# Vector-engine ordering of the batch-preparation pieces in both attention phases, with a reordered piece list in the first

A Trainium2 kernel in raw Bass, reviewed for correctness before it was run.

## The reference

~~~python
import numpy as np
import jax
import jax.numpy as jnp
def _softmax(x, axis=-1):
    return jax.nn.softmax(x, axis=axis)
def _gelu(x):
    return jax.nn.gelu(x, approximate=True)
def _silu(x):
    return jax.nn.silu(x)
def _sigmoid(x):
    return jax.nn.sigmoid(x)
def _layernorm(x, axis=-1, eps=1e-05):
    m = jnp.mean(x, axis=axis, keepdims=True)
    v = jnp.var(x, axis=axis, keepdims=True)
    return (x - m) / jnp.sqrt(v + eps)
def _scatter_add(tgt, idx, src, axis=0):
    return tgt.at[idx].add(src)
def _segment_sum(src, seg, n):
    return jax.ops.segment_sum(src, seg, n)
kernel_name = 'mk_xattn_ffn_d2_seqx_r8_6bc5bf'
def setup_inputs(seed: int=0):
    np.random.seed(seed)
    _w = jnp.asarray
    def _rec_inputs():
        import jax
        import jax.numpy as jnp
        _rk = jax.random.key(seed)
        x = 0.0002417 + 0.9998 * jax.random.normal(jax.random.fold_in(_rk, 1), (16, 56, 128), jnp.float32)
        _lenS = 56 - jax.random.randint(jax.random.fold_in(_rk, 7), (16,), 0, max(1, 56 // 4) + 1, jnp.int32)
        _lenS2 = 1500 - jax.random.randint(jax.random.fold_in(_rk, 8), (16,), 0, max(1, 1500 // 4) + 1, jnp.int32)
        _ctx_1024P = jax.random.normal(jax.random.fold_in(_rk, 11), (16, 16, 128), jnp.float32)
        _ctx_1024c = jax.random.dirichlet(jax.random.fold_in(_rk, 511), 0.3 * jnp.ones((16,), jnp.float32), (16, 1500))
        _ctx_1024t = jnp.einsum('bsk,bkd->bsd', _ctx_1024c, _ctx_1024P)
        _ctx_1024t = _ctx_1024t * jax.lax.rsqrt(jnp.mean(jnp.square(_ctx_1024t)) + 1e-12) * 0.953939
        ctx_1024 = 7.22013e-05 + 1.00017 * (_ctx_1024t + 0.3 * jax.random.normal(jax.random.fold_in(_rk, 611), (16, 1500, 128), jnp.float32))
        return (x, ctx_1024)
    x, ctx_1024 = _rec_inputs()
    def _L0_xattn_setup():
        import jax, jax.numpy as jnp
        import numpy as np
        EMBED = 128
        HEADS = 16
        HEAD_DIM = EMBED // HEADS
        key = jax.random.key(seed)
        ks = jax.random.split(key, 8)
        N, S = (4, 256)
        inp = {'values': jax.random.normal(ks[0], (N, S, EMBED), dtype=jnp.float32), 'keys': jax.random.normal(ks[1], (N, S, EMBED), dtype=jnp.float32), 'queries': jax.random.normal(ks[2], (N, S, EMBED), dtype=jnp.float32), 'W_v': jax.random.normal(ks[3], (EMBED, EMBED), dtype=jnp.float32) / np.sqrt(EMBED), 'W_k': jax.random.normal(ks[4], (EMBED, EMBED), dtype=jnp.float32) / np.sqrt(EMBED), 'W_q': jax.random.normal(ks[5], (EMBED, EMBED), dtype=jnp.float32) / np.sqrt(EMBED), 'W_o': jax.random.normal(ks[6], (EMBED, EMBED), dtype=jnp.float32) / np.sqrt(EMBED), 'b_o': jax.random.normal(ks[7], (EMBED,), dtype=jnp.float32) * 0.01}
        return inp
    _L0_xattn_all = _L0_xattn_setup()
    _L0_xattn_in = {k: v for k, v in _L0_xattn_all.items() if k in ('W_v', 'W_k', 'W_q', 'W_o', 'b_o')}
    del _L0_xattn_all
    def _L0_ffn_setup():
        import jax, jax.numpy as jnp
        import numpy as np
        BEST_K = 2
        def _expert(xf, w1, w3, w2):
            return jax.nn.silu(xf @ w1) * (xf @ w3) @ w2
        key = jax.random.key(seed)
        ks = jax.random.split(key, 9)
        E, S_sh, D, H = (8, 2, 128, 64)
        B, S = (2, 256)
        w = lambda k, shape: jax.random.normal(k, shape, dtype=jnp.float32) * 0.02
        return {'x': jax.random.normal(ks[0], (B, S, D), dtype=jnp.float32), 'router_w': w(ks[1], (D, E)), 'router_b': jnp.zeros((E,), dtype=jnp.float32), 'routed_w1': w(ks[2], (E, D, H)), 'routed_w3': w(ks[3], (E, D, H)), 'routed_w2': w(ks[4], (E, H, D)), 'shared_w1': w(ks[5], (S_sh, D, H)), 'shared_w3': w(ks[6], (S_sh, D, H)), 'shared_w2': w(ks[7], (S_sh, H, D))}
    _L0_ffn_all = _L0_ffn_setup()
    _L0_ffn_in = {k: v for k, v in _L0_ffn_all.items() if k in ('router_w', 'router_b', 'routed_w1', 'routed_w3', 'routed_w2', 'shared_w1', 'shared_w3', 'shared_w2')}
    del _L0_ffn_all
    def _L1_xattn_setup():
        import jax, jax.numpy as jnp
        import numpy as np
        EPS = 1e-05
        def layer_norm(x, g, b):
            mu = jnp.mean(x, axis=-1, keepdims=True)
            var = jnp.var(x, axis=-1, keepdims=True)
            return (x - mu) * jax.lax.rsqrt(var + EPS) * g + b
        key = jax.random.key(seed)
        ks = jax.random.split(key, 8)
        dim, heads, dim_head = (128, 16, 64)
        inner = heads * dim_head
        b, n, m = (8, 512, 64)
        s = dim ** (-0.5)
        return {'x': jax.random.normal(ks[0], (b, n, dim), jnp.float32), 'latents': jax.random.normal(ks[1], (b, m, dim), jnp.float32), 'ln_m_g': jnp.ones((dim,), jnp.float32), 'ln_m_b': jnp.zeros((dim,), jnp.float32), 'ln_l_g': jnp.ones((dim,), jnp.float32), 'ln_l_b': jnp.zeros((dim,), jnp.float32), 'Wq': jax.random.normal(ks[2], (dim, inner), jnp.float32) * s, 'Wkv': jax.random.normal(ks[3], (dim, 2 * inner), jnp.float32) * s, 'Wout': jax.random.normal(ks[4], (inner, dim), jnp.float32) * s}
    _L1_xattn_all = _L1_xattn_setup()
    _L1_xattn_in = {k: v for k, v in _L1_xattn_all.items() if k in ('ln_m_g', 'ln_m_b', 'ln_l_g', 'ln_l_b', 'Wq', 'Wkv', 'Wout')}
    del _L1_xattn_all
    def _L1_ffn_setup():
        import jax, jax.numpy as jnp
        import numpy as np
        B, S, H, E, K, I = (4, 256, 128, 8, 2, 512)
        GATE_EPS = 1e-06
        LN_EPS = 1e-05
        key = jax.random.key(seed)
        k0, k1, k2, k3 = jax.random.split(key, 4)
        x = jax.random.normal(k0, (B, S, H), jnp.float32)
        gate_w = jax.random.normal(k1, (E, H), jnp.float32) * np.float32(np.sqrt(2.0 / (H + E)))
        expert_bias = jnp.zeros((E,), jnp.float32)
        w_up = jax.random.normal(k2, (E, I, H), jnp.float32) * np.float32(np.sqrt(2.0 / (H + I)))
        w_down = jax.random.normal(k3, (E, H, I), jnp.float32) * np.float32(np.sqrt(2.0 / (H + I)))
        return {'x': x, 'gate_w': gate_w, 'expert_bias': expert_bias, 'w_up': w_up, 'w_down': w_down}
    _L1_ffn_all = _L1_ffn_setup()
    _L1_ffn_in = {k: v for k, v in _L1_ffn_all.items() if k in ('gate_w', 'expert_bias', 'w_up', 'w_down')}
    del _L1_ffn_all
    return {'x': x, 'ctx_1024': ctx_1024, 'L0_xattn_W_v': _L0_xattn_in['W_v'], 'L0_xattn_W_k': _L0_xattn_in['W_k'], 'L0_xattn_W_q': _L0_xattn_in['W_q'], 'L0_xattn_W_o': _L0_xattn_in['W_o'], 'L0_xattn_b_o': _L0_xattn_in['b_o'], 'L0_ffn_router_w': _L0_ffn_in['router_w'], 'L0_ffn_router_b': _L0_ffn_in['router_b'], 'L0_ffn_routed_w1': _L0_ffn_in['routed_w1'], 'L0_ffn_routed_w3': _L0_ffn_in['routed_w3'], 'L0_ffn_routed_w2': _L0_ffn_in['routed_w2'], 'L0_ffn_shared_w1': _L0_ffn_in['shared_w1'], 'L0_ffn_shared_w3': _L0_ffn_in['shared_w3'], 'L0_ffn_shared_w2': _L0_ffn_in['shared_w2'], 'L1_xattn_ln_m_g': _L1_xattn_in['ln_m_g'], 'L1_xattn_ln_m_b': _L1_xattn_in['ln_m_b'], 'L1_xattn_ln_l_g': _L1_xattn_in['ln_l_g'], 'L1_xattn_ln_l_b': _L1_xattn_in['ln_l_b'], 'L1_xattn_Wq': _L1_xattn_in['Wq'], 'L1_xattn_Wkv': _L1_xattn_in['Wkv'], 'L1_xattn_Wout': _L1_xattn_in['Wout'], 'L1_ffn_gate_w': _L1_ffn_in['gate_w'], 'L1_ffn_expert_bias': _L1_ffn_in['expert_bias'], 'L1_ffn_w_up': _L1_ffn_in['w_up'], 'L1_ffn_w_down': _L1_ffn_in['w_down']}
def reference(x, ctx_1024, L0_xattn_W_v, L0_xattn_W_k, L0_xattn_W_q, L0_xattn_W_o, L0_xattn_b_o, L0_ffn_router_w, L0_ffn_router_b, L0_ffn_routed_w1, L0_ffn_routed_w3, L0_ffn_routed_w2, L0_ffn_shared_w1, L0_ffn_shared_w3, L0_ffn_shared_w2, L1_xattn_ln_m_g, L1_xattn_ln_m_b, L1_xattn_ln_l_g, L1_xattn_ln_l_b, L1_xattn_Wq, L1_xattn_Wkv, L1_xattn_Wout, L1_ffn_gate_w, L1_ffn_expert_bias, L1_ffn_w_up, L1_ffn_w_down):
    import jax
    import jax.numpy as jnp
    def _L0_xattn_ref(values, keys, queries, W_v, W_k, W_q, W_o, b_o):
        import jax, jax.numpy as jnp
        import numpy as np
        EMBED = 128
        HEADS = 16
        HEAD_DIM = EMBED // HEADS
        N, q_len, _ = queries.shape
        v = (values @ W_v).reshape(N, -1, HEADS, HEAD_DIM)
        k = (keys @ W_k).reshape(N, -1, HEADS, HEAD_DIM)
        q = (queries @ W_q).reshape(N, -1, HEADS, HEAD_DIM)
        energy = jnp.einsum('nqhd,nkhd->nhqk', q, k) / jnp.sqrt(jnp.float32(EMBED))
        attn = jax.nn.softmax(energy, axis=-1)
        out = jnp.einsum('nhqk,nkhd->nqhd', attn, v).reshape(N, q_len, EMBED)
        return out @ W_o + b_o
    def _L0_ffn_ref(x, router_w, router_b, routed_w1, routed_w3, routed_w2, shared_w1, shared_w3, shared_w2):
        import jax, jax.numpy as jnp
        import numpy as np
        BEST_K = 2
        def _expert(xf, w1, w3, w2):
            return jax.nn.silu(xf @ w1) * (xf @ w3) @ w2
        B, S, D = x.shape
        T = B * S
        xf = x.reshape(T, D)
        logits = xf @ router_w + router_b
        topk_vals, topk_idx = jax.lax.top_k(logits, BEST_K)
        sparse = jnp.full_like(logits, -jnp.inf)
        sparse = sparse.at[jnp.arange(T)[:, None], topk_idx].set(topk_vals)
        gates = jax.nn.softmax(sparse, axis=-1)
        routed = jax.vmap(_expert, in_axes=(None, 0, 0, 0))(xf, routed_w1, routed_w3, routed_w2)
        routed_out = jnp.einsum('etd,te->td', routed, gates)
        shared_out = jax.vmap(_expert, in_axes=(None, 0, 0, 0))(xf, shared_w1, shared_w3, shared_w2).sum(axis=0)
        return (routed_out + shared_out).reshape(B, S, D)
    def _L1_xattn_ref(x, latents, ln_m_g, ln_m_b, ln_l_g, ln_l_b, Wq, Wkv, Wout):
        import jax, jax.numpy as jnp
        import numpy as np
        EPS = 1e-05
        def layer_norm(x, g, b):
            mu = jnp.mean(x, axis=-1, keepdims=True)
            var = jnp.var(x, axis=-1, keepdims=True)
            return (x - mu) * jax.lax.rsqrt(var + EPS) * g + b
        heads, dim_head = (16, 64)
        scale = dim_head ** (-0.5)
        x = layer_norm(x, ln_m_g, ln_m_b)
        lat = layer_norm(latents, ln_l_g, ln_l_b)
        b, m, _ = lat.shape
        q = lat @ Wq
        kv_input = jnp.concatenate([x, lat], axis=1)
        kv = kv_input @ Wkv
        k, v = jnp.split(kv, 2, axis=-1)
        def split_heads(t):
            return t.reshape(t.shape[0], t.shape[1], heads, dim_head).transpose(0, 2, 1, 3)
        q, k, v = (split_heads(q), split_heads(k), split_heads(v))
        dots = jnp.einsum('bhid,bhjd->bhij', q, k) * scale
        attn = jax.nn.softmax(dots, axis=-1)
        out = jnp.einsum('bhij,bhjd->bhid', attn, v)
        out = out.transpose(0, 2, 1, 3).reshape(b, m, heads * dim_head)
        return out @ Wout
    def _L1_ffn_ref(x, gate_w, expert_bias, w_up, w_down):
        import jax, jax.numpy as jnp
        import numpy as np
        B, S, H, E, K, I = (4, 256, 128, 8, 2, 512)
        GATE_EPS = 1e-06
        LN_EPS = 1e-05
        logits = jnp.einsum('bsh,eh->bse', x, gate_w) + expert_bias
        weights = jax.nn.softmax(logits, axis=-1)
        top_w, top_i = jax.lax.top_k(weights, K)
        top_w = top_w / (jnp.sum(top_w, axis=-1, keepdims=True) + GATE_EPS)
        sparse_w = jnp.sum(jax.nn.one_hot(top_i, E, dtype=weights.dtype) * top_w[..., None], axis=-2)
        out = jnp.zeros_like(x)
        for e in range(E):
            h = jax.nn.gelu(jnp.einsum('bsh,ih->bsi', x, w_up[e]), approximate=False)
            y = jnp.einsum('bsi,hi->bsh', h, w_down[e])
            out = out + sparse_w[..., e:e + 1] * y
        mu = jnp.mean(out, axis=-1, keepdims=True)
        var = jnp.mean(jnp.square(out - mu), axis=-1, keepdims=True)
        out = (out - mu) * jax.lax.rsqrt(var + LN_EPS)
        return out + x
    x = x + _L0_xattn_ref(ctx_1024, ctx_1024, _layernorm(x, axis=-1), L0_xattn_W_v, L0_xattn_W_k, L0_xattn_W_q, L0_xattn_W_o, L0_xattn_b_o)
    x = x + _L0_ffn_ref(_layernorm(x, axis=-1), L0_ffn_router_w, L0_ffn_router_b, L0_ffn_routed_w1, L0_ffn_routed_w3, L0_ffn_routed_w2, L0_ffn_shared_w1, L0_ffn_shared_w3, L0_ffn_shared_w2)
    x = x + _L1_xattn_ref(ctx_1024, _layernorm(x, axis=-1), L1_xattn_ln_m_g, L1_xattn_ln_m_b, L1_xattn_ln_l_g, L1_xattn_ln_l_b, L1_xattn_Wq, L1_xattn_Wkv, L1_xattn_Wout)
    x = x + _L1_ffn_ref(_layernorm(x, axis=-1), L1_ffn_gate_w, L1_ffn_expert_bias, L1_ffn_w_up, L1_ffn_w_down)
    return x
_drawn_inputs = setup_inputs
def setup_inputs(seed=0):
    import zlib
    import numpy as np
    out = dict(_drawn_inputs(seed))
    spreads = {'L0_ffn_router_b': (0.0, 0.8),
     'L1_xattn_ln_m_g': (1.0, 0.2),
     'L1_xattn_ln_m_b': (0.0, 0.1),
     'L1_xattn_ln_l_g': (1.0, 0.2),
     'L1_xattn_ln_l_b': (0.0, 0.1),
     'L1_ffn_expert_bias': (0.0, 0.1)}
    factors = {'L0_xattn_b_o': 3.204,
     'L0_ffn_router_w': 5.128,
     'L0_ffn_routed_w1': 8.0,
     'L0_ffn_routed_w3': 8.0,
     'L0_ffn_routed_w2': 6.46,
     'L0_ffn_shared_w1': 3.686,
     'L0_ffn_shared_w3': 3.543,
     'L0_ffn_shared_w2': 2.893}
    for name, (base, spread) in spreads.items():
        noise = np.random.default_rng([zlib.crc32(name.encode()), seed]).standard_normal(out[name].shape)
        drawn = base * np.exp(spread * noise) if base else spread * noise
        out[name] = jnp.asarray(drawn.astype(out[name].dtype))
    for name, factor in factors.items():
        out[name] = (out[name] * factor).astype(out[name].dtype)
    return out
~~~

## The kernel before

This version passed the check below.

Parts that the change does not touch are left out, as marked.

~~~python
from contextlib import ExitStack
import concourse.bass as bass
from concourse import mybir
F32 = mybir.dt.float32
F32R = mybir.dt.float32r
BF16 = mybir.dt.bfloat16
U32 = mybir.dt.uint32
ALU = mybir.AluOpType
ACT = mybir.ActivationFunctionType
AX = mybir.AxisListType
B, NQ, D = 16, 56, 128
NCTX = 1500
KT, KP = 12, 125
HEADS = 16
NTOK = B * NQ
TT = NTOK // 128
HALF = NTOK // 2
HQ = HEADS * NQ
PAIR = 2 * NQ
NJ = HEADS // 2
CH = 500
NC = NCTX // CH
HD0, HD1 = 8, 64
GQ = 4 * NQ
VW = 4 * HD0 + 1
VPARTS = 2 * 4 * HD0 + 1
VPAD = 66
MT = HQ // 128
E0, HID0 = 8, 64
E1, I1 = 8, 512
LN_EPS = 1e-5
GATE_EPS = 1e-6
LAG = 2
PB = LAG + 1
SPLIT = (1, 3)
CONSTS = 128 + 4 + 2 + 8 + HEADS + VW
def at_least(eng, sem, count):
    if isinstance(count, int) and count <= 0:
        return
    eng.wait_ge(sem, count)
# ... lines 41 to 57 left out
class StepRing:
    def __init__(self, banks, names, fin, second, full, free):
        self.banks, self.full, self.free = banks, full, free
        self.names, self.ends, self.second = names, fin, second
    def counts(self, name):
        k, bank = self.names.index(name), name in self.second
# ... lines 64 to 69 left out
    def prep(self, name, b):
        P, F, p, f = self.counts(name)
        ends = 0 if isinstance(b, int) and b < 2 else F * (b - 2) + f
        return self.place(name, P * b + p + ends)
    def fin(self, name, b):
        P, F, p, f = self.counts(name)
        prepared = P * B if isinstance(b, int) and b > B - 3 else P * (b + 2) + p
        return self.place(name, prepared + F * b + f)
def woven(heavy, light, n):
    out = []
    for k, h in enumerate(heavy):
        out += [h] + light[n * k:n * k + n]
    return out + light[n * len(heavy):]
def batch_loop(eng, chain, step):
    step(0, 0)
    before = chain.n
    step(1, 1)
    start, stride = chain.n, 2 * (chain.n - before)
    with eng.Fori(1, B // 2 - 1) as i:
        chain.n, chain.offset = start, (i - 1) * stride
        step(2 * i, 0)
        step(2 * i + 1, 1)
    chain.n, chain.offset = start + (B // 2 - 2) * stride, 0
    step(B - 2, 0)
    step(B - 1, 1)
def spread(groups, pieces, weight):
    out, total, n = [], sum(weight(p) for p in pieces), len(groups)
    done, k = 0, 0
    for p in pieces:
        done += weight(p)
        while k < n and (k + 1) * total <= done * n:
            out += groups[k]
            k += 1
        out.append(p)
    return out + sum(groups[k:], [])
def weight(piece):
    kind, name = piece
    if name == ("row", 0):
        return 2
    return {"k": 1.5, "T": 1.5, "q": 1.5}.get(name[0], 1)
def build(nc, A, out):
    x_tok = A["x"].rearrange("b q d -> (b q) d").rearrange("(t p) d -> p t d", p=128)
    out_tok = out.rearrange("b q d -> (b q) d").rearrange("(t p) d -> p t d", p=128)
    ctx_rows = A["ctx_1024"].rearrange("b (p t) d -> b p t d", p=KP)
    with ExitStack() as outer:
        def tensor(stack, name, shape, dt=F32):
            return stack.enter_context(nc.sbuf_tensor(name, shape, dt))
        def sem(name):
            return outer.enter_context(nc.semaphore(name))
        def sems(name, n):
            return [sem(f"{name}{i}") for i in range(n)]
        ps = outer.enter_context(nc.psum_tensor("ps", [128, 8, 512], F32))
        cst = tensor(outer, "cst", [128, CONSTS])
        ident = cst[:, 0:128]
        group_mask = cst[:, 128:132]
        pair_mask = cst[:, 132:134]
        iota8 = cst[:, 134:142]
        head_mask = cst[:, 142:142 + HEADS]
        fold = cst[:, 142 + HEADS:CONSTS]
        ident_bf = tensor(outer, "ident_bf", [128, 128], BF16)
        x_nat = tensor(outer, "x_nat", [128, TT, D])
        h_nat = tensor(outer, "h_nat", [128, TT, D])
        hT = tensor(outer, "hT", [128, NTOK])
        stats = tensor(outer, "stats", [128, TT, 6])
        mv = tensor(outer, "mv", [128, TT, 2])
        rstd = tensor(outer, "rstd", [128, TT])
        ctx_mv = tensor(outer, "ctx_mv", [KP, B * KT, 2])
        with ExitStack() as l0:
            wq0 = tensor(l0, "wq0", [128, 128])
# ... lines 139 to 163 left out
def row_tiles(k):
    return range(0, 3) if k == 0 else range(2 * k + 1, 2 * k + 3)
def split_tiles(t):
    return sum(1 for i in range(t) if i % 4 in SPLIT)
def row_columns(k):
    return slice(128 * row_tiles(k).start, 128 * row_tiles(k).stop)
def transposed_tiles(h):
    return range(0, 4) if h == 0 else range(4, TT)
def phase_queries(nc, A, sem, sems, ps, T):
    cst, ident, ident_bf, x_nat, h_nat, hT, q_parts = (
# ... lines 174 to 178 left out
    wq3 = T["l0"].enter_context(nc.sbuf_tensor("wq3", [128, 4, 3, 32], F32))
# ... lines 180 to 238 left out
def phase_attention0(nc, A, sem, sems, ps, T, ctx_rows):
    ident, ident_bf, q_parts, AT0, ctx_mv = (T[k] for k in "ident ident_bf q_parts AT0 ctx_mv".split())
    SCALE = 1.0 / float(D) ** 0.5
    STACK = 12 * 16
    with ExitStack() as st:
        def sb(name, shape, dt=F32):
            return st.enter_context(nc.sbuf_tensor(name, shape, dt))
        ctx = [sb(f"a_ctx{s}", [KP, KT, D]) for s in range(2)]
        ctxT = sb("a_ctxT", [128, NCTX])
        k_hi = sb("a_k_hi", [128, NCTX], F32R)
        k_lo = sb("a_k_lo", [128, NCTX], F32R)
        k_bf = sb("a_k_bf", [128, NCTX], BF16)
        k_parts = [sb(f"a_k_parts{s}", [97, 4, NCTX], F32R) for s in range(2)]
        vals = [[sb(f"a_vals{s}{c}", [KP, KT // 4, 4, VPAD], F32R if c in SPLIT else F32) for c in range(4)]
                for s in range(2)]
        q_rows = [sb(f"a_q_rows{s}", [97, 4, 4, NQ], F32R) for s in range(2)]
        q_bf = sb("a_q_bf", [128, HQ], BF16)
        qT = T["qT"]
        mx = sb("a_mx", [128, MT, NC])
        negm = sb("a_negm", [128, MT], BF16)
        P = [sb(f"a_P{k}", [KP, 4, GQ]) for k in range(PB)]
        P_hi = [sb(f"a_P_hi{k}", [KP, 4, GQ], F32R) for k in range(PB)]
        P_lo = [sb(f"a_P_lo{k}", [KP, 4, GQ], F32R) for k in range(PB)]
        c_st = sb("a_c_st", [KP, KT, 6])
        c_mv = sb("a_c_mv", [KP, KT, 2])
        rden = sb("a_rden", [PAIR, NJ])
        o_T = sb("a_o_T", [VPARTS, HQ])
        o_sel = sb("a_o_sel", [PAIR, 4, 2, HD0])
        o_nat = sb("a_o_nat", [PAIR, 2 * NJ, HD0])
        ctx_in, k_stacked = sems("a_ctx_in", 2), sems("a_k_stacked", 2)
        ctx_measured = sem("a_ctx_measured")
        sp_turn = sem("a_sp_turn")
        aux_full, aux_free = sems("a_aux_full", 2), sems("a_aux_free", 2)
        k_bf_ready, q_ready, negm_ready, const_ready = (sem("a_" + n) for n in
                                                        "k_bf_ready q_ready negm_ready const_ready".split())
        s_full, exp_done = sems("a_s_full", 2), sems("a_exp_done", 2)
        lo_ready, v_hi_ready, pv_done, o_ready, o_free = (sem("a_" + n) for n in "lo_ready v_hi_ready pv_done o_ready o_free".split())
        own_v = sem("a_own_v")
        fin = [("o_nat",), ("oT",)]
        maxima = [("max", c, j) for c in range(NC) for j in range(MT)]
        rows = [("row", k) for k in range(3)]
        aux_names = [("o_nat",), ("ctxT", 0), ("k", 0), ("ctxT", 1), ("oT",)] \
            + woven([("k", 1), ("ctxT", 2), ("k", 2)] + [("v", c) for c in range(4)], maxima, 3) + rows
        names = [n for n in aux_names if n not in fin]
        aux = StepRing([6, 7], aux_names, fin, maxima + [("ctxT", 0), ("ctxT", 1), ("row", 1)], aux_full, aux_free)
        ring = aux.prep
        def order(b):
            first, last = isinstance(b, int) and b == 0, isinstance(b, int) and b == B - 1
            groups = []
            for t in range(KT):
                groups.append([("scores", t)])
                if t:
                    groups[-1].append(("part", t - 1))
                elif not first:
                    groups[-1].append(("late part", KT - 1))
                if t >= LAG:
                    groups += [[("weigh", (t - LAG, h))] for h in range(2)]
                elif not first:
                    groups += [[("late", (t + KT - LAG, h))] for h in range(2)]
            if not first:
                groups[3 * LAG - 1].append(("copy", None))
            rest = [("fin" if n in fin else "prepare", n) for n in aux_names if not (first if n in fin else last)]
            return sum(groups[:3 * LAG + 1], []) + spread(groups[3 * LAG + 1:-2], rest, weight) + sum(groups[-2:], [])
        with nc.Block() as block:
            @block.sync
            def _(sp):
                def load(b, s):
                    if not (isinstance(b, int) and b < 2):
                        bank, full, free, u = ring(("ctxT", NC - 1), b - 2)
                        sp.wait_ge(free, u + 1)
                        sp.sem_inc(sp_turn, 1)
                        sp.wait_ge(ctx_measured, b - 1)
                    sp.dma_start(ctx[s][:], ctx_rows[b]).then_inc(ctx_in[s], 16)
                def stack(b, s):
                    if not (isinstance(b, int) and b < 2):
                        sp.wait_ge(pv_done, KT * (b - 1))
                        sp.sem_inc(sp_turn, 1)
                    bank, full, free, u = ring(("k", NC - 1), b)
                    sp.wait_ge(free, u + 1)
                    for g in range(4):
                        for r, part in enumerate((k_hi, k_hi, k_lo)):
                            sp.dma_start(k_parts[s][32 * r:32 * r + 32, g, :].bitcast(F32),
                                         part[32 * g:32 * g + 32, :].bitcast(F32)).then_inc(k_stacked[s], 16)
                load(0, 0)
                load(1, 1)
# ... lines 324 to 333 left out
            def _(pool):
                for s in range(2):
                    for c in range(4):
                        if c not in SPLIT:
                            nc.gpsimd.memset(vals[s][c][:, :, :, 4 * HD0:VPARTS - 1], 0.0)
                        ones = vals[s][c][:, :, :, VPARTS - 1:]
                        nc.gpsimd.memset(ones.bitcast(F32) if c in SPLIT else ones, 1.0)
                nc.gpsimd.memset(o_nat[:, NJ:, :], 0.0).then_inc(const_ready, 1)
                def step(b, s):
                    at_least(pool, negm_ready, b)
# ... lines 344 to 359 left out
            def _(v):
                chain = Chain(v, own_v)
                def prepare(b, s, name):
                    kind, c = name[0:2]
                    bank, full, free, u = ring(name, b)
                    if kind == "ctxT":
                        if c == 0:
                            v.wait_ge(ctx_in[s], 8 * (b - s) + 16)
# ... lines 368 to 390 left out
                    elif kind == "max":
                        v.wait_ge(full, u + 1)
                        nc.vector.tensor_reduce(mx[:, name[2], c:c + 1], ps[:, bank, 0:CH], AX.X, ALU.max).then_inc(free, 1)
                        if name == ("max", NC - 1, MT - 1):
                            v.wait_ge(free, u + 1)
                            nc.vector.tensor_reduce(negm[:], mx[:], AX.X, ALU.max, negate=True).then_inc(negm_ready, 1)
                    else:
                        v.wait_ge(full, u + 1)
                        cols = row_columns(c)
                        nc.vector.tensor_copy(q_rows[s][96:97].rearrange("p g h q -> p (g h q)")[:, cols],
                                              ps[96:97, bank, 0:cols.stop - cols.start]).then_inc(free, 1)
                def finish(b, s):
                    bank, full, free, u = aux.fin(("o_nat",), b)
                    v.wait_ge(full, u + 1)
                    o = ps[0:PAIR, bank, 0:NJ * VW].rearrange("p (g a w) -> p g a w", g=4, a=2)
                    for a in range(2):
                        nc.vector.tensor_scalar(o_sel[:, :, a, :], o[:, :, a, 16 * a:16 * a + 8],
                                                T["pair_mask"][0:PAIR, 0:1], None, ALU.mult)
                    chain.link(nc.vector.reciprocal(rden[:].rearrange("p (g a) -> p g a", g=4), o[:, :, :, VW - 1]))
                    for a in range(2):
                        last = nc.vector.scalar_tensor_tensor(o_sel[:, :, a, :], o[:, :, a, 16 * a + 8:16 * a + 16],
                                                              T["pair_mask"][0:PAIR, 1:2], o_sel[:, :, a, :], ALU.mult, ALU.add)
                    last.then_inc(free, 1)
                    v.wait_ge(free, u + 1)
                    nc.vector.tensor_tensor(o_nat[:, 0:NJ, :], o_sel[:].rearrange("p g a d -> p (g a) d"),
                                            rden[:].unsqueeze(2).broadcast_to((PAIR, NJ, HD0)), ALU.mult).then_inc(o_ready, 1)
                def part(b, t):
                    if t % 4 not in SPLIT:
                        return
                    v.wait_ge(exp_done[t % 2], KT // 2 * b + t // 2 + 1)
                    nc.vector.tensor_tensor(P_lo[t % PB][:], P[t % PB][:], P_hi[t % PB][:].bitcast(F32),
                                            ALU.subtract).then_inc(lo_ready, 1)
                def step(b, s):
                    for kind, what in order(b):
                        if kind == "part":
                            part(b, what)
                        elif kind == "late part":
                            part(b - 1, what)
                        elif kind == "fin":
                            if what == ("o_nat",):
                                finish(b - 1, 1 - s)
                        elif kind == "prepare":
                            prepare(b + 1, 1 - s, what)
                for s in range(2):
                    nc.vector.memset(k_parts[s][96:97].bitcast(F32), 1.0).then_inc(const_ready, 1)
                for n in names:
                    prepare(0, 0, n)
                batch_loop(v, chain, step)
                part(B - 1, KT - 1)
                finish(B - 1, 1)
            @block.scalar
            def _(act):
                def prepare(b, s, name):
                    kind = name[0]
                    if kind not in ("ctxT", "k", "v"):
                        return
                    c = name[1]
                    bank, full, free, u = ring(name, b)
                    act.wait_ge(full, u + 1)
                    cols = slice(c * CH, (c + 1) * CH)
                    if kind == "ctxT":
                        nc.scalar.activation(ctxT[:, cols], ps[:, bank, 0:CH], ACT.Copy).then_inc(free, 1)
                    elif kind == "k":
                        if c == 0 and not (isinstance(b, int) and b == 0):
                            act.wait_ge(k_stacked[1 - s], STACK // 2 * (b - 2 + s) + STACK)
                        nc.scalar.activation(k_hi[:, cols], ps[:, bank, 0:CH], ACT.Copy)
                        nc.scalar.activation(k_bf[:, cols], ps[:, bank, 0:CH], ACT.Copy).then_inc(k_bf_ready, 1)
                    else:
                        nc.scalar.activation(
                            vals[s][c][:, :, :, 0:4 * HD0],
                            ps[0:KP, bank, 0:384].rearrange("p (t g w) -> p t g w", t=3, g=4),
                            ACT.Copy).then_inc(v_hi_ready if c in SPLIT else free, 1)
                def copy_out(b):
                    act.wait_ge(pv_done, KT * (b + 1))
                    nc.scalar.activation(o_T[:].rearrange("p (h c) -> p h c", h=2), ps[0:VPARTS, 4:6, 0:HALF],
                                         ACT.Copy).then_inc(o_free, 1)
                def finish(b):
                    bank, full, free, u = aux.fin(("oT",), b)
                    act.wait_ge(full, u + 1)
                    nc.scalar.activation(AT0[:, :, bass.ds(b * NQ, NQ)],
                                         ps[0:64, bank, 0:PAIR].rearrange("p (a q) -> p a q", a=2), ACT.Copy).then_inc(free, 1)
                def step(b, s):
                    for kind, what in order(b):
                        if kind == "scores":
                            t = what
                            scores = ps[0:KP, 2 * (t % 2):2 * (t % 2) + 2, 0:HALF]
                            at_least(act, pv_done, KT * b + t + 1 - PB)
# ... lines 478 to 483 left out
                        elif kind == "copy":
                            copy_out(b - 1)
                        elif kind == "fin":
                            if what == ("oT",):
                                finish(b - 1)
                        elif kind == "prepare":
                            prepare(b + 1, 1 - s, what)
                for n in names:
                    prepare(0, 0, n)
                batch_loop(act, Chain(act, None), step)
                copy_out(B - 1)
                finish(B - 1)
            @block.tensor
            def _(pe):
                def prepare(b, s, name):
                    kind = name[0]
                    bank, full, free, u = ring(name, b)
                    at_least(pe, free, u)
                    if kind == "ctxT":
                        c = name[1]
                        if c == 0:
# ... lines 505 to 508 left out
                    elif kind == "k":
                        c = name[1]
                        _, _, free_t, ut = ring(("ctxT", c), b)
                        pe.wait_ge(free_t, ut + 1)
                        last = nc.tensor.matmul(ps[:, bank, 0:CH], T["wk0"][:], ctxT[:, c * CH:(c + 1) * CH],
                                                start=True, stop=True)
                    elif kind == "v":
                        c = name[1]
                        for k in range(3):
                            last = nc.tensor.matmul(ps[0:KP, bank, 128 * k:128 * (k + 1)],
                                                    ctxT[:, (c + 4 * k) * KP:(c + 4 * k + 1) * KP], T["wv0"][:],
                                                    start=True, stop=True)
                    elif kind == "max":
# ... lines 522 to 525 left out
                        last = nc.tensor.matmul(ps[:, bank, 0:CH], q_bf[:, 128 * j:128 * (j + 1)],
                                                k_bf[:, c * CH:(c + 1) * CH], start=True, stop=True)
                    else:
                        if name[1] == 0:
                            pe.wait_ge(negm_ready, b + 1)
# ... lines 531 to 534 left out
                def finish(b, name):
                    bank, full, free, u = aux.fin(name, b)
                    pe.wait_ge(free, u)
                    if name == ("o_nat",):
                        pe.wait_ge(o_free, b + 1)
                        for j in range(NJ):
                            last = nc.tensor.matmul(ps[0:PAIR, bank, VW * j:VW * (j + 1)], o_T[:, PAIR * j:PAIR * (j + 1)],
                                                    T["fold"][0:VPARTS], start=True, stop=True)
                    else:
                        pe.wait_ge(o_ready, b + 1)
                        last = nc.tensor.transpose(ps[:, bank, 0:PAIR], o_nat[:].rearrange("p j d -> p (j d)"),
                                                   ident[0:PAIR, 0:PAIR])
                    last.then_inc(full, 1)
                def weigh(b, s, t, h):
                    if t == 0 and h == 0:
                        at_least(pe, o_free, b)
                    split = t % 4 in SPLIT
                    if h == 0 and split:
                        pe.wait_ge(lo_ready, KT // 4 * len(SPLIT) * b + split_tiles(t) + 1)
                    elif h == 0:
                        pe.wait_ge(exp_done[t % 2], KT // 2 * b + t // 2 + 1)
                    for a in range(2):
                        g = 2 * h + a
                        for n, probs in enumerate((P_hi, P_lo) if split else (P,)):
                            last = nc.tensor.matmul(ps[0:VPAD, 4 + h, GQ * a:GQ * (a + 1)], vals[s][t % 4][:, t // 4, g, :],
                                                    probs[t % PB][:, g, :], start=(t == 0 and a == 0 and n == 0),
                                                    stop=(t == KT - 1 and (n == 1 or not split)), skip_group_check=True)
                    if h:
                        last.then_inc(pv_done, 1)
                def step(b, s):
                    for kind, what in order(b):
                        if kind == "scores":
                            t = what
                            if t == 0:
                                _, _, free, ur = ring(("row", 2), b)
# ... lines 570 to 594 left out
def phase_ffn0(nc, A, sem, sems, ps, T):
    ident, x_nat, h_nat, hT, AT0 = (T[k] for k in "ident x_nat h_nat hT AT0".split())
    EP = E0 // 2 + 1
    with ExitStack() as st:
        def sb(name, shape, dt=F32):
            return st.enter_context(nc.sbuf_tensor(name, shape, dt))
# ... lines 601 to 608 left out
        H = sb("f_H", [128, EP, NTOK])
# ... lines 610 to 758 left out
def phase_attention1(nc, A, sem, sems, ps, T, ctx_rows):
    ident, ident_bf, x_nat, h_nat, ctx_mv, AT1 = (T[k] for k in "ident ident_bf x_nat h_nat ctx_mv AT1".split())
    SCALE = float(HD1) ** -0.5
    INNER = HEADS * HD1
    NT = KT + 1
    with ExitStack() as st:
        def sb(name, shape, dt=F32, stack=st):
            return stack.enter_context(nc.sbuf_tensor(name, shape, dt))
# ... lines 767 to 771 left out
        with ExitStack() as pre:
# ... lines 773 to 775 left out
            M = [sb(f"b_M{i}", [128, 128], stack=pre) for i in range(2)]
# ... lines 777 to 885 left out
        P = sb("b_P", [KP, 2, HALF])
# ... lines 887 to 889 left out
        U = [sb(f"b_U{i}", [128, HEADS, NQ]) for i in range(2)]
        rden = sb("b_rden", [NQ, HEADS])
        o_nat = sb("b_o_nat", [NQ, HEADS, HD1])
        ctx_in = sem("b_ctx_in")
        aux_full, aux_free = sems("b_aux_full", 2), sems("b_aux_free", 2)
        s_full, exp_done = sems("b_s_full", 2), sems("b_exp_done", 2)
        (zero_ready, lo_ready, pv_done, y_ready, parts_ready, hi_ready, l_ready, Q_bf_ready, mx_ready, Q_ready, u_free, own_v, own_p, pool_turn,
         pe_turn) = (sem("b_" + n) for n in
            "zero_ready lo_ready pv_done y_ready parts_ready hi_ready l_ready Q_bf_ready mx_ready Q_ready u_free own_v own_p pool_turn pe_turn".split())
        fin = [("Ul", h) for h in range(2)] + [("out", k) for k in range(4)] + [("oT", h) for h in range(2)]
        maxima = [("max", c, j) for c in range(NC) for j in range(MT)]
        rows = [("row", k) for k in range(3)]
        aux_names = [("Ul", 0), ("Ul", 1), ("l_nat",), ("q",), ("T", 0), ("Q", 0, 0), ("Q", 0, 1)] \
            + woven([("out", 0), ("T", 1), ("out", 1), ("out", 2), ("T", 2), ("out", 3), ("oT", 0), ("Q", 1, 0), ("oT", 1),
                     ("Q", 1, 1)], maxima, 2) + [("max_l",)] + rows
        prep = [n for n in aux_names if n not in fin]
        ring = StepRing([6, 7], aux_names, fin, maxima + [("Ul", 1), ("q",), ("Q", 0, 0), ("max_l",), ("row", 1)],
                        aux_full, aux_free)
        aux_prep, aux_fin = ring.prep, ring.fin
        def order(b):
            first, last = isinstance(b, int) and b == 0, isinstance(b, int) and b == B - 1
            groups = []
            for t in range(NT):
                groups.append([("scores", t)])
                if t:
                    groups[-1].append(("part", t - 1))
                if t >= LAG:
                    groups += [[("weigh", (t - LAG, h))] for h in range(2)]
                elif t + NT - LAG < KT and not first:
                    groups += [[("late", (t + NT - LAG, h))] for h in range(2)]
                if t == LAG - 2 and not first:
                    groups.append([("copy", None)] + [("fin", n) for n in fin if n[0] == "Ul"])
            rest = [("fin" if n in fin else "prepare", n) for n in aux_names[2:] if not (first if n in fin else last)]
            return sum(groups[:5], []) + spread(groups[5:-5], rest, weight) + sum(groups[-5:], [])
        def s_use(b, t):
            return t % 2, b * (NT // 2 + 1 if t % 2 == 0 else NT // 2) + t // 2
        with nc.Block() as block:
            @block.sync
# ... lines 928 to 933 left out
            def _(pool):
                def step(b, s):
                    if not (isinstance(b, int) and b == 0):
                        pool.wait_ge(hi_ready, NC * b)
                        pool.sem_inc(pool_turn, 1)
# ... lines 939 to 943 left out
                    pool.sem_inc(pool_turn, 1)
                    if not (isinstance(b, int) and b == 0):
                        pool.wait_ge(parts_ready, b)
                        pool.sem_inc(pool_turn, 1)
# ... lines 948 to 955 left out
                    pool.sem_inc(pool_turn, 1)
                    if not (isinstance(b, int) and b < 2):
                        pool.wait_ge(pv_done, KT * (b - 1))
                        pool.sem_inc(pool_turn, 1)
# ... lines 960 to 969 left out
            def _(v):
                chain = Chain(v, own_v)
                def prepare(b, s, name):
                    kind = name[0]
                    bank, fu, fr, u = aux_prep(name, b)
# ... lines 975 to 1004 left out
                    elif kind == "max_l":
                        v.wait_ge(fu, u + 1)
                        nc.vector.tensor_reduce(mx[:, NC, :], ps[:, bank, 0:MT * NQ].rearrange("p (j k) -> p j k", j=MT), AX.X,
                                                ALU.max).then_inc(fr, 1)
                        v.wait_ge(fr, u + 1)
                        nc.vector.tensor_reduce(negm[:], mx[:].rearrange("p c j -> p j c"), AX.X, ALU.max,
                                                negate=True).then_inc(mx_ready, 1)
                    else:
                        v.wait_ge(fu, u + 1)
                        cols = row_columns(name[1])
                        for i in range(2):
                            row = Q_f[i][0:1, cols]
                            last = nc.vector.tensor_tensor(row, row, ps[0:1, bank, 0:cols.stop - cols.start], ALU.add)
                        last.then_inc(fr, 1)
                        v.wait_ge(fr, u + 1)
                        for i in range(2):
                            last = nc.vector.tensor_copy(Q_hi[s][i][:, cols], Q_f[i][:, cols])
                        chain.link(last)
                        for i in range(2):
                            last = nc.vector.tensor_tensor(Q_lo[s][i][:, cols], Q_f[i][:, cols],
                                                           Q_hi[s][i][:, cols].bitcast(F32), ALU.subtract)
                        last.then_inc(Q_ready, 1)
                def finish(b, name):
                    kind, k = name
                    if kind != "out":
                        return
                    bank, fu, fr, u = aux_fin(name, b)
                    v.wait_ge(fu, u + 1)
                    o = ps[0:NQ, bank, 0:4 * (HD1 + 1)].rearrange("p (h w) -> p h w", h=4)
                    chain.link(nc.vector.reciprocal(rden[:, 4 * k:4 * k + 4], o[:, :, HD1]))
                    nc.vector.tensor_tensor(o_nat[:, 4 * k:4 * k + 4, :], o[:, :, 0:HD1],
                                            rden[:, 4 * k:4 * k + 4].unsqueeze(2).broadcast_to((NQ, 4, HD1)),
                                            ALU.mult).then_inc(fr, 1)
                def step(b, s):
                    for kind, what in order(b):
                        if kind == "part":
                            k, u = s_use(b, what)
                            v.wait_ge(exp_done[k], u + 1)
                            nc.vector.tensor_tensor(P_lo[what % PB][:], P[:], P_hi[what % PB][:].bitcast(F32),
                                                    ALU.subtract).then_inc(lo_ready, 1)
                        elif kind == "fin":
                            finish(b - 1, what)
                        elif kind == "prepare":
                            prepare(b + 1, 1 - s, what)
                for buf in l_hi + l_lo:
                    nc.vector.memset(buf[:, NQ:].bitcast(F32), 0.0)
                for buf in l_nat + [P_l]:
                    nc.vector.memset(buf[:], 0.0)
                last = nc.vector.memset(q_bd, 0.0)
                chain.link(last)
                v.sem_inc(zero_ready, 1)
                for n in prep:
                    prepare(0, 0, n)
                batch_loop(v, chain, step)
                for n in fin:
                    finish(B - 1, n)
            @block.scalar
            def _(act):
                def prepare(b, s, name):
                    kind = name[0]
                    if kind not in ("T", "l_nat"):
                        return
                    bank, fu, fr, u = aux_prep(name, b)
                    act.wait_ge(fu, u + 1)
                    if kind == "T":
                        c = name[1]
                        cols = slice(c * CH, (c + 1) * CH)
                        if c == 0:
                            at_least(act, mx_ready, b)
                        nc.scalar.activation(yT_hi[s][:, cols], ps[:, bank, 0:CH], ACT.Copy)
                        nc.scalar.activation(yT_bf[:, cols], ps[:, bank, 0:CH], ACT.Copy).then_inc(hi_ready, 1)
                    else:
                        nc.scalar.activation(l_nat[s][0:NQ], ps[0:NQ, bank, 0:D], ACT.Copy).then_inc(fr, 1)
                def copy_out(b):
# ... lines 1079 to 1081 left out
                def finish(b, name):
# ... lines 1083 to 1087 left out
                    if kind == "Ul":
                        nc.scalar.activation(U[1][:, 8 * k:8 * k + 8, :].rearrange("p h q -> p (h q)"), ps[:, bank, 0:HALF],
                                             ACT.Copy).then_inc(fr, 1)
                    else:
                        nc.scalar.activation(AT1[:, 4 * k:4 * k + 4, bass.ds(b * NQ, NQ)],
                                             ps[:, bank, 0:4 * NQ].rearrange("p (j q) -> p j q", j=4), ACT.Copy).then_inc(fr, 1)
                def step(b, s):
                    for kind, what in order(b):
                        if kind == "scores":
                            t = what
                            k, u = s_use(b, t)
                            act.wait_ge(s_full[k], u + 1)
# ... lines 1100 to 1108 left out
                        elif kind == "copy":
                            copy_out(b - 1)
                        elif kind == "fin":
                            finish(b - 1, what)
                        elif kind == "prepare":
                            prepare(b + 1, 1 - s, what)
                act.wait_ge(zero_ready, 1)
                for n in prep:
                    prepare(0, 0, n)
                batch_loop(act, Chain(act, None), step)
                copy_out(B - 1)
                for n in fin:
                    finish(B - 1, n)
            @block.tensor
            def _(pe):
                def prepare(b, s, name):
                    kind = name[0]
                    bank, fu, fr, u = aux_prep(name, b)
# ... lines 1127 to 1155 left out
                    elif kind == "max_l":
                        pe.wait_ge(Q_bf_ready, 2 * b + 2)
                        for j in range(MT):
                            last = nc.tensor.matmul(ps[:, bank, NQ * j:NQ * (j + 1)], Q_bf[1][:, 128 * j:128 * (j + 1)],
                                                    l_bf[:], start=True, stop=True)
                    else:
                        if name[1] == 0:
                            pe.wait_ge(mx_ready, b + 1)
# ... lines 1164 to 1256 left out
def phase_ffn1(nc, A, sem, sems, ps, T, out_tok):
    ident, x_nat, h_nat, hT, AT1 = (T[k] for k in "ident x_nat h_nat hT AT1".split())
    KI = I1 // 128
    with ExitStack() as st:
        def sb(name, shape, dt=F32):
            return st.enter_context(nc.sbuf_tensor(name, shape, dt))
# ... lines 1263 to 1270 left out
        H = [sb(f"g_H{k}", [128, KI, NTOK]) for k in range(2)]
# ... lines 1272 to 1440 left out
_INS = ["x", "ctx_1024", "L0_xattn_W_v", "L0_xattn_W_k", "L0_xattn_W_q", "L0_xattn_W_o", "L0_xattn_b_o",
# ... lines 1442 to 1459 left out
def kernel(**inputs):
# ... lines 1461 to 1465 left out
    for name, a in [(n, inputs[n]) for n in _INS] + [("consts", constants())]:
        a = np.ascontiguousarray(a)
        arrays[f"in_{name}_dram"] = a
        aps[name] = nc.dram_tensor(f"in_{name}_dram", a.shape, mybir.dt.from_np(a.dtype), kind="ExternalInput").ap()
    out = nc.dram_tensor("out_0_dram", (B, NQ, D), F32, kind="ExternalOutput").ap()
# ... lines 1471 to 1474 left out
~~~

## The change

The Vector engine's part of a "k", "v" or "T" piece must wait until ScalarE has made the high part from the same PSUM bank, so VectorE idles there. A new helper, `delayed`, lets VectorE run two of its own later items before it returns to such a piece, so that the ScalarE copy is hidden behind useful work. In the first attention phase, `aux_names` is also reordered so that both early context transposes come before the first key projection. The other engines keep the order that `order(b)` gives.

~~~diff
--- before.py
+++ after.py
@@ -101,8 +101,20 @@
             out += groups[k]
             k += 1
         out.append(p)
     return out + sum(groups[k:], [])
+def delayed(items, slow, by):
+    out, held = [], []
+    for item in items:
+        held = [(n - 1, i) for n, i in held]
+        if slow(item):
+            held.append((by, item))
+            held = held
+        else:
+            out.append(item)
+        out += [i for n, i in held if n <= 0]
+        held = [(n, i) for n, i in held if n > 0]
+    return out + [i for _, i in held]
 def weight(piece):
     kind, name = piece
     if name == ("row", 0):
         return 2
@@ -276,9 +288,9 @@
         own_v = sem("a_own_v")
         fin = [("o_nat",), ("oT",)]
         maxima = [("max", c, j) for c in range(NC) for j in range(MT)]
         rows = [("row", k) for k in range(3)]
-        aux_names = [("o_nat",), ("ctxT", 0), ("k", 0), ("ctxT", 1), ("oT",)] \
+        aux_names = [("ctxT", 0), ("o_nat",), ("ctxT", 1), ("k", 0), ("oT",)] \
             + woven([("k", 1), ("ctxT", 2), ("k", 2)] + [("v", c) for c in range(4)], maxima, 3) + rows
         names = [n for n in aux_names if n not in fin]
         aux = StepRing([6, 7], aux_names, fin, maxima + [("ctxT", 0), ("ctxT", 1), ("row", 1)], aux_full, aux_free)
         ring = aux.prep
@@ -420,9 +432,10 @@
                     v.wait_ge(exp_done[t % 2], KT // 2 * b + t // 2 + 1)
                     nc.vector.tensor_tensor(P_lo[t % PB][:], P[t % PB][:], P_hi[t % PB][:].bitcast(F32),
                                             ALU.subtract).then_inc(lo_ready, 1)
                 def step(b, s):
-                    for kind, what in order(b):
+                    items = [i for i in order(b) if i[0] in ("part", "late part", "prepare") or i == ("fin", ("o_nat",))]
+                    for kind, what in delayed(items, lambda i: i[0] == "prepare" and i[1][0] in ("k", "v"), 2):
                         if kind == "part":
                             part(b, what)
                         elif kind == "late part":
                             part(b - 1, what)
@@ -1035,9 +1048,10 @@
                     nc.vector.tensor_tensor(o_nat[:, 4 * k:4 * k + 4, :], o[:, :, 0:HD1],
                                             rden[:, 4 * k:4 * k + 4].unsqueeze(2).broadcast_to((NQ, 4, HD1)),
                                             ALU.mult).then_inc(fr, 1)
                 def step(b, s):
-                    for kind, what in order(b):
+                    items = [i for i in order(b) if i[0] in ("part", "prepare") or i[0] == "fin" and i[1][0] == "out"]
+                    for kind, what in delayed(items, lambda i: i[0] == "prepare" and i[1][0] == "T", 2):
                         if kind == "part":
                             k, u = s_use(b, what)
                             v.wait_ge(exp_done[k], u + 1)
                             nc.vector.tensor_tensor(P_lo[what % PB][:], P[:], P_hi[what % PB][:].bitcast(F32),
~~~

## The check

The check is the build for the chip, then a run in the instruction-level simulator with its race detector on. The run must end, and the outputs must be finite and agree with the reference within bounds. The ways it can end:

A. it passes
B. a data race: two accesses to the same memory (SBUF, PSUM or DRAM) that nothing orders, a PSUM bank conflict among them
C. a semaphore race: a wait that different increments can meet, or an increment or clear that is not ordered with a wait and can change what the wait sees
D. deadlock or hang: instructions wait on each other for ever, whether the build finds the cycle, the simulator stops, or the run times out
E. NaN or inf turns up in an output or on the way
F. wrong values: finite, but they differ from the reference by more than the check allows
G. a read of memory that was never written or still holds another tile's data, or an access out of bounds
H. the build refuses the kernel: no space, an operand or instruction that the hardware rules do not allow, or a check of the builder such as low-precision accumulation
I. the chip stops the program with an error

## The review, before the run

**Ring protocol.** Banks 6 and 7 are each a strict chain of uses. PE runs `at_least(pe, free, u)` before every piece, so it needs all earlier uses of that bank freed. A reader waits `full >= u + 1`, and whoever finishes the piece increments `free`. PE still follows `order(b)` and is in order. Only VectorE is permuted. Moving a VectorE item X that frees its bank behind Y is therefore safe only if Y does not wait for PE work at or beyond PE's next use of X's bank.

**Who frees "k".** ScalarE's "k" branch ends in `.then_inc(k_bf_ready, 1)` and never touches `free`. GpSimd cannot access PSUM (the Trainium skill, PSUM page). The release of a "k" bank must therefore come from VectorE's delayed piece. The SP stacking wait on `ring(("k", NC - 1), b)` agrees with this.

**Attention 0, step 0 (least trusted place).** "k" is not in `second`, so `("k",0)` and `("k",1)` both use bank 6. The maxima use bank 7.
- There are no fins at b = 0. `spread` gets 23 groups and total weight 36.5, so one group per 1.587.
- Running weights are ctxT0 1, ctxT1 2, k0 3.5, k1 5, max(0,0) 6, max(0,1) 7.
- The second group, `[scores 4, part 3]`, lands before k0. Only weigh groups land between k0 and max(0,1).
- VectorE's filtered list reads part 3, k0, k1, max(0,0), max(0,1), and so on.
- `delayed(..., 2)` holds k0 at 2. Item k1 lowers it to 1 and is itself held, because `held.append((by, item))` flushes nothing. Item max(0,0) lowers k0 to 0, but max(0,0) is appended first.
- VectorE's order becomes part 3, max(0,0), k0, max(0,1), k1.

Semaphore values, preparing b = 1:
- Bank 6 has 10 preparation uses per batch: three k, ctxT2, four v, row0 and row2. PE at k1 waits `free >= 11`. The count is 10 until VectorE performs k0.
- Bank 7 has 24 per batch. VectorE at max(0,0) waits `full >= 27`. The count is 26, and PE's matmul for max(0,0) comes after k1.

PE waits for VectorE's k0, and VectorE waits for PE's max. No other engine can raise either count. The prologue does not go through `delayed`, so the run reaches step 0 and stops there.

**Middle steps.** With 27 groups and total 38.5, the order is part 2, k0, oT, k1, max(0,0). VectorE again takes max(0,0) before k0. PE would stop already at oT, also a bank 6 use.

**Attention 1.** "T" is likewise freed only by VectorE.
- At b = 0, part 3 falls between Q00 and Q01, so T0 is released before Q01.
- In middle steps there are 28 groups and total 43. Q01 reaches weight 6 against 6.143 for `[scores 3, part 2]`, so no part intervenes.
- VectorE would run Q00, Q01, T0 while PE's Q01, in bank 6, waits for T0. This is a second cycle of the same kind.

**Checked and safe.**
- Later held pieces: k1 and k2 are each followed by three maxima before the next bank 6 use. The v pieces have the same spacing.
- ctxT1 before k0: ScalarE frees ctxT0 and ctxT1 in order. PE's k0 waits `free_t >= ut + 1`, which is monotone and met only after the ctxT0 copy.
- Reuse of `ctxT`: the copy waits on `full`, which follows the previous batch's PE reads in program order.
- Filters: the dropped items ("scores", "weigh", "late", "copy", "oT", and "Ul" in attention 1) were no-ops on VectorE. No part is lost, and `delayed` returns whatever it still holds.
- Chain counts follow emitted order, and the steps in the loop have one shape.
- Shapes, dtypes, arithmetic and initial writes are unchanged, so numerics and unwritten reads are not at risk.

**Chances.** A 3%, B 1%, C 1%, D 92%, E 0.5%, F 1%, G 0.5%, H 0.5%, I 0.5%.

Forecast: D

## The result

The version deadlocked.

~~~text
DeadlockException: Deadlock detected!
simulate(): machine quiescent with 19 timeline(s) still parked — deadlock:
  core 0 I-10645: parked on SemWait { wait: SyncWait { sync_type: semaphore, id: 124, ant_name: Some("a_negm_ready"), wait_mode: sem_ge_reg, wait_value: None, wait_reg: Some("Pool_tmp_382") }, receive_overhead_ns: 8 }
  core 0 I-1413: parked on SemWait { wait: SyncWait { sync_type: semaphore, id: 118, ant_name: Some("a_aux_full0"), wait_mode: sem_ge_imm, wait_value: Some(12), wait_reg: None }, receive_overhead_ns: 8 }
  core 0 I-1414: parked on DeviceAcquire { device: Engine { engine: Activation, component: WAIT_STAGE }, role: OTHER, parts: DeviceParts { mask: 65535, mode: 0 } }
  core 0 I-1416: parked on DeviceAcquire { device: Engine { engine: Activation, component: WAIT_STAGE }, role: OTHER, parts: DeviceParts { mask: 65535, mode: 0 } }
  core 0 I-200: parked on SemWait { wait: SyncWait { sync_type: semaphore, id: 120, ant_name: Some("a_aux_free0"), wait_mode: sem_ge_imm, wait_value: Some(14), wait_reg: None }, receive_overhead_ns: 0 }
  core 0 I-2176: parked on SemWait { wait: SyncWait { sync_type: semaphore, id: 120, ant_name: Some("a_aux_free0"), wait_mode: sem_ge_imm, wait_value: Some(11), wait_reg: None }, receive_overhead_ns: 12 }
  core 0 I-566: parked on SemWait { wait: SyncWait { sync_type: semaphore, id: 119, ant_name: Some("a_aux_full1"), wait_mode: sem_ge_imm, wait_value: Some(27), wait_reg: None }, receive_overhead_ns: 7 }
  core 0 I-568: parked on DeviceAcquire { device: Engine { engine: DVE, component: WAIT_STAGE }, role: OTHER, parts: DeviceParts { mask: 65535, mode: 0 } }
  core 0 I-570: parked on DeviceAcquire { device: Engine { engine: DVE, component: WAIT_STAGE }, role: OTHER, parts: DeviceParts { mask: 65535, mode: 0 } }
  core 0 I-572: parked on DeviceAcquire { device: Engine { engine: DVE, component: WAIT_STAGE }, role: OTHER, parts: DeviceParts { mask: 65535, mode: 0 } }
  core 0 I-574: parked on DeviceAcquire { device: Engine { engine: DVE, component: WAIT_STAGE }, role: OTHER, parts: DeviceParts { mask: 65535, mode: 0 } }
  core 0 I-575: parked on DeviceAcquire { device: Engine { engine: DVE, component: WAIT_STAGE }, role: OTHER, parts: DeviceParts { mask: 65535, mode: 0 } }
  core 0 I-576: parked on DeviceAcquire { device: Engine { engine: DVE, component: WAIT_STAGE }, role: OTHER, parts: DeviceParts { mask: 65535, mode: 0 } }
  core 0 I-577: parked on DeviceAcquire { device: Engine { engine: DVE, component: WAIT_STAGE }, role: OTHER, parts: DeviceParts { mask: 65535, mode: 0 } }
[cut]
~~~

## The repair

A later version passed the same check. Against the failing version:

~~~diff
--- before.py
+++ after.py
@@ -97,29 +97,30 @@
     done, k = 0, 0
     for p in pieces:
         done += weight(p)
         while k < n and (k + 1) * total <= done * n:
             out += groups[k]
             k += 1
         out.append(p)
     return out + sum(groups[k:], [])
 def delayed(items, slow, by):
-    out, held = [], []
+    out, held, left = [], [], 0
     for item in items:
-        held = [(n - 1, i) for n, i in held]
         if slow(item):
-            held.append((by, item))
-            held = held
+            out += held
+            held, left = [item], by
         else:
             out.append(item)
-        out += [i for n, i in held if n <= 0]
-        held = [(n, i) for n, i in held if n > 0]
-    return out + [i for _, i in held]
+            left -= 1
+            if left <= 0:
+                out += held
+                held = []
+    return out + held
 def weight(piece):
     kind, name = piece
     if name == ("row", 0):
         return 2
     return {"k": 1.5, "T": 1.5, "q": 1.5}.get(name[0], 1)
 def build(nc, A, out):
     x_tok = A["x"].rearrange("b q d -> (b q) d").rearrange("(t p) d -> p t d", p=128)
     out_tok = out.rearrange("b q d -> (b q) d").rearrange("(t p) d -> p t d", p=128)
     ctx_rows = A["ctx_1024"].rearrange("b (p t) d -> b p t d", p=KP)
@@ -1044,19 +1045,19 @@
                     bank, fu, fr, u = aux_fin(name, b)
                     v.wait_ge(fu, u + 1)
                     o = ps[0:NQ, bank, 0:4 * (HD1 + 1)].rearrange("p (h w) -> p h w", h=4)
                     chain.link(nc.vector.reciprocal(rden[:, 4 * k:4 * k + 4], o[:, :, HD1]))
                     nc.vector.tensor_tensor(o_nat[:, 4 * k:4 * k + 4, :], o[:, :, 0:HD1],
                                             rden[:, 4 * k:4 * k + 4].unsqueeze(2).broadcast_to((NQ, 4, HD1)),
                                             ALU.mult).then_inc(fr, 1)
                 def step(b, s):
                     items = [i for i in order(b) if i[0] in ("part", "prepare") or i[0] == "fin" and i[1][0] == "out"]
-                    for kind, what in delayed(items, lambda i: i[0] == "prepare" and i[1][0] == "T", 2):
+                    for kind, what in delayed(items, lambda i: i[0] == "prepare" and i[1][0] == "T", 1):
                         if kind == "part":
                             k, u = s_use(b, what)
                             v.wait_ge(exp_done[k], u + 1)
                             nc.vector.tensor_tensor(P_lo[what % PB][:], P[:], P_hi[what % PB][:].bitcast(F32),
                                                     ALU.subtract).then_inc(lo_ready, 1)
                         elif kind == "fin":
                             finish(b - 1, what)
                         elif kind == "prepare":
                             prepare(b + 1, 1 - s, what)
~~~

## Which parts matter

Each of these was run through the same check:

- only the part of the repair at lines 106 to 116 (from `out, held = [], []`) of the failing version: deadlocked, as before
- only the part of the repair at lines 1053 to 1053 (from `for kind, what in delayed(items, lambda i: i[0] == "prepare" and i[1][`) of the failing version: deadlocked, as before

## Why

**The fault.** `delayed` keeps every slow item on its own countdown. A new slow item lowers the older countdown but flushes nothing unless that countdown reaches zero:

    held = [(n - 1, i) for n, i in held]
    if slow(item):
        held.append((by, item))

VectorE alone releases a "k" bank. ScalarE's "k" branch ends in `.then_inc(k_bf_ready, 1)`. PE waits `at_least(pe, free, u)` before every piece that it prepares and `pe.wait_ge(free, u)` before every piece that it finishes, so VectorE must not, ahead of the held piece, wait for PE work at or beyond the next use of the held piece's bank.

**How the run stops.** In attention 0, step 0 prepares batch 1. VectorE's filtered list reads part 3, k0, k1, max(0,0), max(0,1). With `by` 2, item k1 lowers k0 to 1, and max(0,0) lowers it to 0 but is appended first. The code orders are:

- PE: k0, k1, then max(0,0).
- VectorE: part 3, max(0,0), then k0, max(0,1), k1.

PE at k1 waits for VectorE's k0, which stands after max(0,0) in VectorE's code. VectorE at max(0,0) waits for PE's max(0,0), which stands after k1 in PE's code.

**The counts.**

- Bank 6 has 10 preparation uses per batch, so k0 of batch 1 is use 10 and k1 is use 11. PE needs `a_aux_free0` at 11, as I-2176 prints.
- Bank 7 has 24 uses per batch: 21 maxima, ctxT0, ctxT1 and row1. Uses 24 and 25 are the two transposes, so max(0,0) is use 26. VectorE needs `a_aux_full1` at 27, as I-566 prints.

The other named waits are victims. ScalarE at k1 wants `a_aux_full0` at 12 (I-1413). SP's stacking wait for k2, bank 6 use 13, wants `a_aux_free0` at 14 (I-200). The `a_negm_ready` wait depends on VectorE's last maximum.

**The repair.** In the helper, `out += held` before `held, left = [item], by` flushes k0 as soon as k1 arrives. VectorE's order becomes k0, max(0,0), max(0,1), k1. PE's next bank 6 use after k1 is ctxT2, three maxima later, so k1 is released in time.

That alone still deadlocked, and attention 1 supplies the reason. `("T", 0)` and `("Q", 0, 1)` both use bank 6, and no slow item follows T0 closely. In middle steps no part falls between the two Q pieces. With `by` 2, VectorE runs Q00, Q01, T0, while PE's Q01 needs T0's release. Changing the 2 to 1 gives Q00, T0, Q01.

The change to 1 alone also deadlocked, as expected: attention 0 calls the helper with its own 2 and stops as before. Both parts are needed, and both cure the order itself. They silence nothing.

The reordered `aux_names` stays in the passing version, so it is not a fault on its own. It does bring k0 and k1 together in VectorE's list. With the old list, ctxT1 stands between them and the failing helper would have released k0 in time there (worked by hand, not run). Attention 1 would still have had its cycle.

**Not settled.** The partial runs carry no tool text, so where each stopped is inferred. The VectorE lines that release "k" and "T" are among those left out. That VectorE releases them follows from the other engines' code and from the counts.

## On a chip

It would hang on a chip too. The Trainium skill's TensorE page says that ScalarE and VectorE queues are strict FIFO and that TensorE only pulls weight loads ahead, so nothing could reorder its way out of the cycle. The run would then end in an execution timeout, since the debugging page lists unsatisfiable semaphore waits as a cause of hangs.

## The review in hindsight

The review forecast D and was right about the first cycle. The deciding step was running `delayed` on the filtered list and noticing that k1 "is itself held, because `held.append((by, item))` flushes nothing". That puts max(0,0) ahead of k0. Its two predicted waits, `free >= 11` for PE and `full >= 27` for VectorE, are the values that the tool printed.

It also predicted the second cycle in attention 1, down to the middle steps, where no part stands between Q00 and Q01. The runs of parts agree: the helper's repair alone still deadlocked.

One small gap is that its line on later held pieces covers k1, k2 and the v pieces but not T1 and T2. Those are followed by two maxima before the next bank 6 use, so nothing was missed.

## What to carry to other kernels

When one engine's program order is permuted and the others keep theirs, list for each postponed item which counter it releases and which engine waits on that counter next. The postponed item must come before anything that depends on work beyond that wait. Trace a delay helper with two slow items side by side, and trace the list after filtering, since dropped items can bring two slow ones together. Check each place that calls the helper separately: here the same delay of 2 got a different cure in each phase.
